# A change to a kernel

A Trainium2 kernel in Tile. Each change is traced through the code before it is run; then its result is given, and at the end why.

## The inputs

From the reference program:

~~~python
kernel_name = 'mk_adj_preln_d2_adj_1024_4aee23'
def setup_inputs(seed: int = 0):
    np.random.seed(seed)
    _w = jnp.asarray
    def _rec_inputs():
        import jax
        import jax.numpy as jnp
        _gk = jax.random.key(seed)
        x = -0.0003929 + 0.9999 * jax.random.normal(jax.random.fold_in(_gk, 1), (32, 512, 1024), jnp.float32)
        _a = jax.random.bernoulli(jax.random.fold_in(_gk, 2), 0.015625, (512, 512))
        _a = jnp.logical_or(_a, jnp.swapaxes(_a, -1, -2))
        _a = jnp.logical_or(_a, jnp.eye(512, dtype=bool))
        _af = _a.astype(jnp.float32)
        _af = _af * jax.random.uniform(jax.random.fold_in(_gk, 3), (512, 512), jnp.float32, 0.05, 0.198159)
        adj = _af
        return x, adj
    x, adj = _rec_inputs()
    def _L0_gnn_setup():
        import jax, jax.numpy as jnp
        import numpy as np
        NEG_SLOPE = 0.01
        key = jax.random.key(seed)
        k1, k2, k3, k4, k5 = jax.random.split(key, 5)
        B, C, N, O = (32, 512, 1024, 512)
        x = jax.random.normal(k1, (B, C, N), dtype=jnp.float32)
        wq = jax.random.normal(k2, (C,), dtype=jnp.float32) * (1.0 / np.sqrt(C))
        wk = jax.random.normal(k3, (C,), dtype=jnp.float32) * (1.0 / np.sqrt(C))
        wm = jax.random.normal(k4, (O, C), dtype=jnp.float32) * (1.0 / np.sqrt(C))
        bm = jax.random.normal(k5, (O,), dtype=jnp.float32) * 0.01
        return {'x': x, 'wq': wq, 'wk': wk, 'wm': wm, 'bm': bm}
    _L0_gnn_all = _L0_gnn_setup()
    _L0_gnn_in = {k: v for k, v in _L0_gnn_all.items() if k in ('wq', 'wk', 'bm', )}
    del _L0_gnn_all
    def _L1_gnn_setup():
        import jax, jax.numpy as jnp
        import numpy as np
        DIM = 199
        K_HOP = 3
        def _khop_support(n, k):
            A = np.eye(n, dtype=np.float64)
            idx = np.arange(n)
            A[idx, (idx + 1) % n] = 1.0
            A[(idx + 1) % n, idx] = 1.0
            S = np.linalg.matrix_power(A, k)
            return (S > 0).astype(np.float32)
        key = jax.random.key(seed)
        kx, kk = jax.random.split(key)
        batch, n, f = (256, DIM, 1024)
        x = jax.random.normal(kx, (batch, n, f), dtype=jnp.float32)
        support = jnp.asarray(_khop_support(n, K_HOP))
        limit = float(np.sqrt(6.0 / (n + n)))
        kernel = jax.random.uniform(kk, (n, n), minval=-limit, maxval=limit, dtype=jnp.float32)
        bias = jnp.zeros((f,), dtype=jnp.float32)
        return {'x': x, 'support': support, 'kernel': kernel, 'bias': bias}
    _L1_gnn_all = _L1_gnn_setup()
    _L1_gnn_in = {k: v for k, v in _L1_gnn_all.items() if k in ('bias', )}
    del _L1_gnn_all
    return {
        "x": x,
        "adj": adj,
        "L0_gnn_wq": _L0_gnn_in["wq"],
        "L0_gnn_wk": _L0_gnn_in["wk"],
        "L0_gnn_bm": _L0_gnn_in["bm"],
        "L1_gnn_bias": _L1_gnn_in["bias"],
    }
~~~

## The kernel

This version passes the check below.

~~~python
from contextlib import ExitStack
import concourse.bass as bass
import concourse.tile as tile
from concourse import mybir
from concourse.bass import ts
from concourse.masks import make_identity, make_lower_triangular, make_upper_triangular
from concourse._compat import with_exitstack
F32 = mybir.dt.float32
BF16 = mybir.dt.bfloat16
U32 = mybir.dt.uint32
AF = mybir.ActivationFunctionType
ALU = mybir.AluOpType
AX = mybir.AxisListType
P = 128
HALF = 512
SLOPE = 0.01
EPS = 1e-5
DATA = 126
SPLIT = 31
ROUND = 12582912.0
FAR = -1.0e30
@with_exitstack
def kernel_body(
    ctx: ExitStack,
    tc: tile.TileContext,
    x: bass.AP,
    adj: bass.AP,
    wq: bass.AP,
    wk: bass.AP,
    bm: bass.AP,
    bias: bass.AP,
    out: bass.AP,
):
    nc = tc.nc
    B, C, N = x.shape
    NC = C // P
    NN = N // P
    NH = N // HALF
    NB = N // DATA + 1
    W = C + 1
    const = ctx.enter_context(tc.tile_pool(name="const", bufs=1))
    xp = ctx.enter_context(tc.tile_pool(name="xp", bufs=4 * NC))
    hp = ctx.enter_context(tc.tile_pool(name="hp", bufs=NC))
    vp = ctx.enter_context(tc.tile_pool(name="vp", bufs=5))
    vsp = ctx.enter_context(tc.tile_pool(name="vsp", bufs=1))
    tp = ctx.enter_context(tc.tile_pool(name="tp", bufs=3))
    gp = ctx.enter_context(tc.tile_pool(name="gp", bufs=2))
    rp = ctx.enter_context(tc.tile_pool(name="rp", bufs=4))
    wp = ctx.enter_context(tc.tile_pool(name="wp", bufs=1))
    sp = ctx.enter_context(tc.tile_pool(name="sp", bufs=2))
    dr = ctx.enter_context(tc.tile_pool(name="dr", bufs=1, space=bass.MemoryType.DRAM))
    ps = ctx.enter_context(tc.tile_pool(name="ps", bufs=2, space=bass.MemoryType.PSUM))
    ps_s = ctx.enter_context(tc.tile_pool(name="ps_s", bufs=1, space=bass.MemoryType.PSUM))
    adjn = gp.tile([P, NC, C], F32, tag="G", name="adjn")
    nc.sync.dma_start(adjn, adj.rearrange("(r p) c -> p r c", p=P))
    wqk = const.tile([P, NC, 2], F32, name="wqk")
    nc.scalar.dma_start(wqk[:, :, 0], wq.rearrange("(c p) -> p c", p=P))
    nc.scalar.dma_start(wqk[:, :, 1], wk.rearrange("(c p) -> p c", p=P))
    bm_sb = const.tile([P, NC], F32, name="bm_sb")
    nc.scalar.dma_start(bm_sb, bm.rearrange("(c p) -> p c", p=P))
    bias_sb = const.tile([P, N], F32, name="bias_sb")
    nc.scalar.dma_start(bias_sb, bias.partition_broadcast(P))
    ident = const.tile([P, P], F32, name="ident")
    make_identity(nc, ident)
    before = const.tile([P, P], F32, name="before")
    make_lower_triangular(nc, before, diag=False)
    mask_b = const.tile([P, P], F32, name="mask_b")
    make_upper_triangular(nc, mask_b, diag=False)
    nc.vector.memset(mask_b[:, 0:1], 1.0)
    mask_a = const.tile([P, P], F32, name="mask_a")
    make_lower_triangular(nc, mask_a, diag=True)
    nc.vector.memset(mask_a[:, 32:33], 1.0)
    ones = const.tile([P, P], F32, name="ones")
    nc.vector.memset(ones, 1.0)
    eps_sb = const.tile([P, 1], F32, name="eps_sb")
    nc.vector.memset(eps_sb, EPS)
    nbm = const.tile([P, NC], F32, name="nbm")
    nc.vector.tensor_scalar(nbm, bm_sb, -1.0, None, ALU.mult)
    vds = [dr.tile([NB * P, W], F32, name=f"vd_{i}") for i in range(2)]
    tds = [dr.tile([NB * P, 2 * W], F32, name=f"td_{i}") for i in range(2)]
    qds = [dr.tile([NN, P], F32, name=f"qd_{i}") for i in range(2)]
    pad = vp.tile([P, W], F32, tag="v", name="pad")
    nc.vector.memset(pad, 0.0)
    nc.vector.memset(pad[:, C : C + 1], FAR)
    for i in range(2):
        for h in range(NB):
            nc.sync.dma_start(vds[i][ts(h, P), :], pad)
    wmT = const.tile([P, NC, C], F32, name="wmT")
    for c in range(NC):
        pt = ps.tile([P, HALF], F32, tag="mm", name=f"pt_{c}")
        for o in range(NC):
            nc.tensor.transpose(pt[:, ts(o, P)], adjn[:, o, ts(c, P)], ident)
        nc.vector.tensor_copy(wmT[:, c, :], pt)
    wsq = const.tile([P, NC, C], F32, name="wsq")
    nc.gpsimd.tensor_tensor(wsq, adjn, adjn, ALU.mult)
    steps = []
    def at(t, f, *args):
        steps.append((t, len(steps), f, args))
    class Batch:
        pass
    def load(s):
        s.x = []
        for c in range(NC):
            t = xp.tile([P, N], F32, tag="x", name=f"x_{s.b}_{c}")
            nc.sync.dma_start(t, x[s.b, ts(c, P), :])
            s.x.append(t)
    def stats(s, layer, c):
        if c == 0:
            s.mv = sp.tile([P, NC, 2], F32, tag=f"mv{layer}", name=f"mv{layer}_{s.b}")
        st = sp.tile([P, NH, 6], F32, tag=f"st{layer}", name=f"st{layer}_{s.b}_{c}")
        for i in range(NH):
            nc.vector.bn_stats(st[:, i, :], s.x[c][:, ts(i, HALF)])
        nc.vector.bn_aggr(s.mv[:, c, :], st.rearrange("p i s -> p (i s)"))
    def norm(s, layer):
        std = sp.tile([P, NC], F32, tag=f"std{layer}", name=f"std{layer}_{s.b}")
        nc.scalar.activation(std, s.mv[:, :, 1], AF.Sqrt, bias=eps_sb)
        s.rstd = sp.tile([P, NC], F32, tag=f"rstd{layer}", name=f"rstd{layer}_{s.b}")
        nc.vector.reciprocal(s.rstd, std)
        s.nmr = sp.tile([P, NC], F32, tag=f"nmr{layer}", name=f"nmr{layer}_{s.b}")
        nc.vector.scalar_tensor_tensor(s.nmr, s.mv[:, :, 0], -1.0, s.rstd, ALU.mult, ALU.mult)
        s.h = []
    def relu(s, layer, c):
        h = hp.tile([P, N], F32, tag=f"h{layer}", name=f"h{layer}_{s.b}_{c}")
        nc.scalar.activation(
            h, s.x[c], AF.Relu, bias=s.nmr[:, c : c + 1], scale=s.rstd[:, c : c + 1]
        )
        s.h.append(h)
        if layer == 0:
            nc.gpsimd.tensor_scalar(
                s.x[c], s.x[c], bm_sb[:, c : c + 1], 1.0, ALU.add, ALU.mult
            )
        else:
            nc.gpsimd.tensor_tensor(s.x[c], s.x[c], bias_sb, ALU.add)
    def scores(s):
        pq = ps_s.tile([P, NN, 2], F32, tag="small", name=f"pq_{s.b}")
        for j in range(NN):
            for c in range(NC):
                nc.tensor.matmul(
                    pq[:, j, :], s.h[c][:, ts(j, P)], wqk[:, c, :],
                    start=(c == 0), stop=(c == NC - 1),
                )
        s.qk = sp.tile([P, 2, NN], F32, tag="qk", name=f"qk_{s.b}")
        nc.vector.tensor_copy(s.qk, pq.rearrange("p j t -> p t j"))
        pr = ps_s.tile([NN, P], F32, tag="small", name=f"pr_{s.b}")
        nc.tensor.transpose(pr, s.qk[:, 0, :], ident)
        qt = sp.tile([NN, P], F32, tag="qt", name=f"qt_{s.b}")
        nc.vector.tensor_copy(qt, pr)
        qd = qds[s.b % 2]
        nc.sync.dma_start(qd, qt)
        s.qrow = wp.tile([P, N], F32, tag="qrow", name=f"qrow_{s.b}")
        nc.sync.dma_start(s.qrow, qd.rearrange("j p -> (j p)").partition_broadcast(P))
    def factors(s):
        qmax = sp.tile([P, 1], F32, tag="qmax", name=f"qmax_{s.b}")
        nc.vector.tensor_reduce(qmax, s.qrow, AX.X, ALU.max)
        s.nq = sp.tile([P, 2], F32, tag="nq", name=f"nq_{s.b}")
        nc.vector.tensor_scalar(s.nq[:, 0:1], qmax, -1.0, None, ALU.mult)
        nc.vector.tensor_scalar(s.nq[:, 1:2], qmax, -SLOPE, None, ALU.mult)
        top = sp.tile([P, NN], F32, tag="top", name=f"top_{s.b}")
        nc.vector.tensor_scalar(top, s.qk[:, 1, :], qmax, 0.0, ALU.add, ALU.max)
        s.B = sp.tile([P, NN], F32, tag="B", name=f"B_{s.b}")
        nc.scalar.activation(s.B, top, AF.Exp, scale=SLOPE - 1.0)
        s.cnt = sp.tile([P, 3, NN], F32, tag="cnt", name=f"cnt_{s.b}")
        s.sgn = sp.tile([P, NN], F32, tag="sgn", name=f"sgn_{s.b}")
    def rank(s, j):
        qc = s.qk[:, 0, j : j + 1]
        junk = wp.tile([P, N], BF16, tag="junk", name=f"junk_{s.b}_{j}")
        first = 0.0
        if j:
            nc.vector.tensor_scalar(
                junk[:, 0 : j * P], s.qrow[:, 0 : j * P], qc, None, ALU.is_le, ALU.add,
                accum_out=s.cnt[:, 0, j : j + 1],
            )
            first = s.cnt[:, 0, j : j + 1]
        nc.vector.tensor_scalar(
            junk[:, j * P :], s.qrow[:, j * P :], qc, first, ALU.is_lt, ALU.add,
            accum_out=s.cnt[:, 1, j : j + 1],
        )
        nc.vector.scalar_tensor_tensor(
            junk[:, ts(j, P)], s.qrow[:, ts(j, P)], qc, before, ALU.is_equal, ALU.mult,
            accum_out=s.cnt[:, 2, j : j + 1],
        )
    def low(s, j):
        junk = wp.tile([P, N], BF16, tag="junk2", name=f"junk2_{s.b}_{j}")
        nc.scalar.activation(
            junk, s.qrow, AF.Sign, bias=s.qk[:, 1, j : j + 1], accum_out=s.sgn[:, j : j + 1]
        )
    def rows_of(rk, name, b):
        t = sp.tile([P, NN], F32, tag="it", name=f"it{name}_{b}")
        nc.vector.tensor_scalar(
            t, rk, 1.0 / DATA, 0.5 / DATA - 0.5, ALU.mult, ALU.add
        )
        nc.vector.tensor_scalar(t, t, ROUND, -ROUND, ALU.add, ALU.add)
        g = sp.tile([P, NN], F32, tag="ig", name=f"ig{name}_{b}")
        nc.vector.scalar_tensor_tensor(g, t, -float(DATA), rk, ALU.mult, ALU.add)
        nc.vector.tensor_scalar(g, g, SPLIT - 0.5, 1.0, ALU.is_gt, ALU.add)
        nc.vector.scalar_tensor_tensor(t, t, 2.0, rk, ALU.mult, ALU.add)
        idx = sp.tile([P, NN], U32, tag=f"idx{name}", name=f"idx{name}_{b}")
        nc.vector.tensor_tensor(idx, t, g, ALU.add)
        return idx
    def to_rows(s):
        rk = sp.tile([P, NN], F32, tag="rk", name=f"rk_{s.b}")
        nc.vector.tensor_tensor(rk, s.cnt[:, 1, :], s.cnt[:, 2, :], ALU.add)
        s.idx = rows_of(rk, "q", s.b)
    def from_rows(s):
        rk = sp.tile([P, NN], F32, tag="rk2", name=f"rk2_{s.b}")
        nc.vector.tensor_scalar(rk, s.sgn, -0.5, N / 2.0, ALU.mult, ALU.add)
        nc.vector.tensor_scalar(rk, rk, ROUND, -ROUND, ALU.add, ALU.add)
        s.idg = rows_of(rk, "r", s.b)
    def value(s, j):
        pv = ps.tile([P, HALF], F32, tag="mm", name=f"pv_{s.b}_{j}")
        for c in range(NC):
            nc.tensor.matmul(
                pv, s.h[c][:, ts(j, P)], wmT[:, c, :], start=(c == 0), stop=(c == NC - 1)
            )
        s.pv[j] = pv
    def spread(s, j):
        v = vp.tile([P, W], F32, tag="v", name=f"v_{s.b}_{j}")
        nc.gpsimd.tensor_copy(v[:, C:W], s.qk[:, 0, j : j + 1])
        nc.scalar.copy(v[:, 0:C], s.pv.pop(j))
        s.v[j] = v
    def scatter(s, j):
        nc.gpsimd.indirect_dma_start(
            vds[s.b % 2][:, :], bass.IndirectOffsetOnAxis(ap=s.idx[:, j : j + 1], axis=0),
            s.v.pop(j)[:, :], None,
        )
    def fetch(s):
        s.vs = vsp.tile([P, NB, W], F32, tag="vs", name=f"vs_{s.b}")
        for h in range(NB):
            g = h // 2 if h % 2 == 0 else NB - 1 - h // 2
            nc.sync.dma_start(s.vs[:, g, :], vds[s.b % 2][ts(g, P), :])
    def weights(s):
        s.w = sp.tile([P, 2, NB], F32, tag="w", name=f"w_{s.b}")
        nc.scalar.activation(s.w[:, 0, :], s.vs[:, :, C], AF.Exp, bias=s.nq[:, 0:1])
        nc.scalar.activation(
            s.w[:, 1, :], s.vs[:, :, C], AF.Exp, bias=s.nq[:, 1:2], scale=SLOPE
        )
        e = sp.tile([P, 2, NB], F32, tag="e", name=f"e_{s.b}")
        nc.vector.memset(e, 0.0)
        for h in range(NB - 2, -1, -1):
            nc.vector.tensor_tensor(
                e[:, 0, h : h + 1], e[:, 0, h + 1 : h + 2], s.w[:, 0, h + 1 : h + 2], ALU.add
            )
        for h in range(1, NB):
            nc.vector.tensor_tensor(
                e[:, 1, h : h + 1], e[:, 1, h - 1 : h], s.w[:, 1, h - 1 : h], ALU.add
            )
        pd = ps_s.tile([P, 2, NB], F32, tag="small", name=f"pd_{s.b}")
        for k, mask in enumerate((mask_a, mask_b)):
            nc.tensor.matmul(pd[:, k, :], mask, s.w[:, k, :], start=True, stop=False)
            nc.tensor.matmul(pd[:, k, :], ones, e[:, k, :], start=False, stop=True)
        s.den = sp.tile([P, 2, NB], F32, tag="den", name=f"den_{s.b}")
        nc.vector.tensor_copy(s.den, pd)
        nc.gpsimd.memset(s.vs[32:33, NB - 1, 0:C], 0.0)
        nc.gpsimd.memset(s.vs[0:1, 0, 0:C], 0.0)
    def stationary(s, i):
        s.sm[i] = []
        for k, (mask, h, row) in enumerate(((mask_a, NB - 1 - i, 32), (mask_b, i, 0))):
            m = sp.tile([P, P], F32, tag="sm", name=f"sm_{s.b}_{i}_{k}", bufs=6)
            nc.vector.tensor_scalar(
                m, mask, s.w[:, k, h : h + 1], ident[:, row : row + 1], ALU.mult, ALU.add
            )
            s.sm[i].append(m)
    def scan(s, i):
        s.pt[i] = []
        for k, h in enumerate((NB - 1 - i, i)):
            p = ps.tile([P, C], F32, tag="sc", name=f"sc_{s.b}_{i}_{k}", bufs=3)
            nc.tensor.matmul(p, s.sm[i][k], s.vs[:, h, 0:C], start=True, stop=True)
            s.pt[i].append(p)
        s.sm.pop(i)
    def sums(s, i):
        for k, h in enumerate((NB - 1 - i, i)):
            t = tp.tile([P, W], F32, tag="t", name=f"t_{s.b}_{i}_{k}")
            if k == 0:
                nc.vector.tensor_copy(t[:, 0:C], s.pt[i][k])
            else:
                nc.scalar.copy(t[:, 0:C], s.pt[i][k])
            if i < NB - 1:
                row, to = (32, h - 1) if k == 0 else (0, h + 1)
                nc.gpsimd.tensor_copy(s.vs[row : row + 1, to, 0:C], t[row : row + 1, 0:C])
            nc.gpsimd.tensor_copy(t[:, C:W], s.den[:, k, h : h + 1])
            nc.sync.dma_start(tds[s.b % 2][ts(h, P), k * W : (k + 1) * W], t)
        s.pt.pop(i)
    def gather(s, j):
        if j % 4 == 0:
            s.g[j // 4] = gp.tile([P, 4, 2 * W], F32, tag="G", name=f"g_{s.b}_{j // 4}")
        nc.gpsimd.indirect_dma_start(
            s.g[j // 4][:, j % 4, :], None,
            tds[s.b % 2][:, :], bass.IndirectOffsetOnAxis(ap=s.idg[:, j : j + 1], axis=0),
        )
    def share(s, i):
        g = s.g[i]
        bb = s.B[:, 4 * i : 4 * i + 4]
        den = sp.tile([P, 4], F32, tag="dn", name=f"dn_{s.b}_{i}")
        nc.vector.tensor_tensor(den, g[:, :, 2 * W - 1], bb, ALU.mult)
        nc.vector.tensor_tensor(den, den, g[:, :, W - 1], ALU.add)
        rd = sp.tile([P, 2, 4], F32, tag="rd", name=f"rd_{s.b}_{i}")
        nc.vector.reciprocal(rd[:, 0, :], den)
        nc.vector.tensor_tensor(rd[:, 1, :], rd[:, 0, :], bb, ALU.mult)
        s.r[i] = []
        for j in range(4):
            r = rp.tile([P, C], F32, tag="r", name=f"r_{s.b}_{i}_{j}")
            nc.scalar.mul(r, g[:, j, 0:C], rd[:, 0, j : j + 1])
            nc.vector.scalar_tensor_tensor(
                r, g[:, j, W : W + C], rd[:, 1, j : j + 1], r, ALU.mult, ALU.add
            )
            s.r[i].append(r)
    def turn(s, i, o):
        pt = ps.tile([P, HALF], F32, tag="tr", name=f"tr_{s.b}_{i}_{o}")
        for j in range(4):
            nc.tensor.transpose(pt[:, ts(j, P)], s.r[i][j][:, ts(o, P)], ident)
        xh = s.x[o][:, ts(i, HALF)]
        nc.vector.scalar_tensor_tensor(xh, pt, nbm[:, o : o + 1], xh, ALU.max, ALU.add)
    def propagate(s, c, i):
        pg = ps.tile([P, HALF], F32, tag="mm", name=f"pg_{s.b}_{c}_{i}")
        for r in range(NC):
            nc.tensor.matmul(
                pg, wsq[:, r, ts(c, P)], s.h[r][:, ts(i, HALF)],
                start=(r == 0), stop=(r == NC - 1),
            )
        s.pg[c, i] = pg
    def finish(s, c, i):
        xh = s.x[c][:, ts(i, HALF)]
        nc.vector.tensor_tensor(xh, xh, s.pg.pop((c, i)), ALU.add)
        if i == NH - 1:
            nc.sync.dma_start(out[s.b, ts(c, P), :], s.x[c])
    T = 76.0
    for b in range(B):
        s = Batch()
        s.b, s.pv, s.v, s.sm, s.pt, s.g, s.r, s.pg = b, {}, {}, {}, {}, {}, {}, {}
        t0 = b * T
        at(t0 - 65, load, s)
        for c in range(NC):
            at(t0 - 52 + 3 * c, stats, s, 0, c)
            at(t0 - 30 + 2 * c, relu, s, 0, c)
        at(t0 - 38, norm, s, 0)
        at(t0 - 17, scores, s)
        at(t0 - 8, factors, s)
        for j in range(NN):
            at(t0 - 7 + 2 * j, rank, s, j)
            at(t0 - 6 + 2 * j, low, s, j)
            at(t0 + 5 * j, value, s, j)
            at(t0 + 5 * j + 4.5, spread, s, j)
            at(t0 + max(5 * j + 5.5, 11 + j), scatter, s, j)
        at(t0 + 9, to_rows, s)
        at(t0 + 11, from_rows, s)
        at(t0 + 46, fetch, s)
        at(t0 + 66, weights, s)
        for i in range(NB):
            at(t0 + 70 + 4.5 * i, stationary, s, i)
            at(t0 + 76.1 + 4.5 * i, scan, s, i)
            at(t0 + 78.5 + 4.5 * i, sums, s, i)
        for j in range(NN):
            at(t0 + 118 + 1.5 * j, gather, s, j)
        for i in range(2):
            at(t0 + 126 + 7 * i, share, s, i)
            for o in range(NC):
                at(t0 + 132 + 7 * i + o, turn, s, i, o)
        for c in range(NC):
            at(t0 + 152 + 2 * c, stats, s, 1, c)
            at(t0 + 162 + 2 * c, relu, s, 1, c)
        at(t0 + 160, norm, s, 1)
        for c in range(NC):
            for i in range(NH):
                u = 2 * c + i
                at(t0 + 195 + 4.1 * u, propagate, s, c, i)
                at(t0 + 199 + 4.1 * u, finish, s, c, i)
    steps.sort(key=lambda e: e[:2])
    with tc.manual_schedule():
        for _, _, f, args in steps:
            f(*args)
_INS = ["x", "adj", "L0_gnn_wq", "L0_gnn_wk", "L0_gnn_bm", "L1_gnn_bias"]
def kernel(**inputs):
    import numpy as _np
    import concourse.bacc as _bacc
    import concourse.tile as _tile
    from concourse import mybir as _mybir
    from concourse.bass_utils import run_bass_kernel_spmd as _run
    nc = _bacc.Bacc("TRN2", target_bir_lowering=False, num_devices=1)
    arrays, args = {}, []
    for name in _INS:
        a = _np.ascontiguousarray(inputs[name])
        arrays[f"in_{name}_dram"] = a
        args.append(
            nc.dram_tensor(f"in_{name}_dram", a.shape, _mybir.dt.from_np(a.dtype), kind="ExternalInput").ap()
        )
    shape = inputs["x"].shape
    args.append(nc.dram_tensor("out_0_dram", shape, _mybir.dt.float32, kind="ExternalOutput").ap())
    with _tile.TileContext(nc) as tc:
        kernel_body(tc, *args)
    r = _run(nc, [arrays], core_ids=[0])
    return r.results[0]["out_0_dram"]
~~~

## The check

Each version is built for the chip and then run in the instruction-level simulator with its race detector on. The run must end, and the outputs must be finite and agree with the reference within bounds. A version can fail by a data race, a semaphore race, a deadlock, NaN or inf, wrong values, a read of memory that it has not written, or a refusal by the build. The simulator fills memory that was never written with NaN and refuses most reads of bytes that still belong to an earlier tile. Tile gives a tile its slot at its first write; tiles of one tag take their slots in the order in which the code first writes them, while other ready work may be reordered; a deadlock over slots is found when the kernel is built. The race detector takes semaphore waits and drains, with what follows from them, as order. Queue order serves between TensorE's matmuls and transposes, except in the row-tile case below; on another engine it does not order a compute instruction's write after an earlier compute instruction's read, whatever the distance. It also counts as data races, when nothing orders them, two engines on one PSUM bank and 32-partition quadrant, reads included; two matmuls from different row tiles of one tiling mode into one bank and quadrant; and two Pool instructions in which different Q7 cores both read or both write the same 16 partitions, the cores being counted from each operand's start partition. A wait on an engine's compute instruction covers its earlier compute instructions. Most reads of SBUF or PSUM bytes last written under another tensor's name are refused, padding included.

## Change 1, to the kernel above

~~~diff
--- before.py
+++ after.py
@@ -17,8 +17,10 @@
 EPS = 1e-5
 DATA = 126
 SPLIT = 31
+QUAD = 32
 ROUND = 12582912.0
 FAR = -1.0e30
+ORDER = (4, 3, 5, 2, 6, 1, 7, 0, 8)
 @with_exitstack
 def kernel_body(
     ctx: ExitStack,
@@ -37,15 +39,16 @@
     NN = N // P
     NH = N // HALF
     NB = N // DATA + 1
+    NQ = N * QUAD // P
     W = C + 1
     const = ctx.enter_context(tc.tile_pool(name="const", bufs=1))
-    xp = ctx.enter_context(tc.tile_pool(name="xp", bufs=4 * NC))
+    xp = ctx.enter_context(tc.tile_pool(name="xp", bufs=5))
+    yp = ctx.enter_context(tc.tile_pool(name="yp", bufs=7))
     hp = ctx.enter_context(tc.tile_pool(name="hp", bufs=NC))
     vp = ctx.enter_context(tc.tile_pool(name="vp", bufs=5))
-    vsp = ctx.enter_context(tc.tile_pool(name="vsp", bufs=1))
-    tp = ctx.enter_context(tc.tile_pool(name="tp", bufs=3))
+    vsp = ctx.enter_context(tc.tile_pool(name="vsp", bufs=5))
+    tp = ctx.enter_context(tc.tile_pool(name="tp", bufs=4))
     gp = ctx.enter_context(tc.tile_pool(name="gp", bufs=2))
-    rp = ctx.enter_context(tc.tile_pool(name="rp", bufs=4))
     wp = ctx.enter_context(tc.tile_pool(name="wp", bufs=1))
     sp = ctx.enter_context(tc.tile_pool(name="sp", bufs=2))
     dr = ctx.enter_context(tc.tile_pool(name="dr", bufs=1, space=bass.MemoryType.DRAM))
@@ -53,7 +56,8 @@
     ps_s = ctx.enter_context(tc.tile_pool(name="ps_s", bufs=1, space=bass.MemoryType.PSUM))
     adjn = gp.tile([P, NC, C], F32, tag="G", name="adjn")
     nc.sync.dma_start(adjn, adj.rearrange("(r p) c -> p r c", p=P))
-    wqk = const.tile([P, NC, 2], F32, name="wqk")
+    wqk = const.tile([P, NC, QUAD], F32, name="wqk")
+    nc.vector.memset(wqk, 0.0)
     nc.scalar.dma_start(wqk[:, :, 0], wq.rearrange("(c p) -> p c", p=P))
     nc.scalar.dma_start(wqk[:, :, 1], wk.rearrange("(c p) -> p c", p=P))
     bm_sb = const.tile([P, NC], F32, name="bm_sb")
@@ -78,7 +82,7 @@
     nc.vector.tensor_scalar(nbm, bm_sb, -1.0, None, ALU.mult)
     vds = [dr.tile([NB * P, W], F32, name=f"vd_{i}") for i in range(2)]
     tds = [dr.tile([NB * P, 2 * W], F32, name=f"td_{i}") for i in range(2)]
-    qds = [dr.tile([NN, P], F32, name=f"qd_{i}") for i in range(2)]
+    qds = [dr.tile([P // QUAD, NQ], F32, name=f"qd_{i}") for i in range(2)]
     pad = vp.tile([P, W], F32, tag="v", name="pad")
     nc.vector.memset(pad, 0.0)
     nc.vector.memset(pad[:, C : C + 1], FAR)
@@ -104,6 +108,14 @@
             t = xp.tile([P, N], F32, tag="x", name=f"x_{s.b}_{c}")
             nc.sync.dma_start(t, x[s.b, ts(c, P), :])
             s.x.append(t)
+    def reload(s):
+        s.x = []
+        for c in range(NC):
+            t = yp.tile([P, N], F32, tag="y", name=f"y_{s.b}_{c}")
+            nc.sync.dma_start(t, x[s.b, ts(c, P), :])
+            s.x.append(t)
+    def shift(s, c):
+        nc.gpsimd.tensor_scalar(s.x[c], s.x[c], bm_sb[:, c : c + 1], 1.0, ALU.add, ALU.mult)
     def stats(s, layer, c):
         if c == 0:
             s.mv = sp.tile([P, NC, 2], F32, tag=f"mv{layer}", name=f"mv{layer}_{s.b}")
@@ -120,35 +132,39 @@
         nc.vector.scalar_tensor_tensor(s.nmr, s.mv[:, :, 0], -1.0, s.rstd, ALU.mult, ALU.mult)
         s.h = []
     def relu(s, layer, c):
-        h = hp.tile([P, N], F32, tag=f"h{layer}", name=f"h{layer}_{s.b}_{c}")
+        h = hp.tile(
+            [P, N], F32, tag=f"h{layer}", name=f"h{layer}_{s.b}_{c}", bufs=NC + 1 - layer
+        )
         nc.scalar.activation(
             h, s.x[c], AF.Relu, bias=s.nmr[:, c : c + 1], scale=s.rstd[:, c : c + 1]
         )
         s.h.append(h)
-        if layer == 0:
-            nc.gpsimd.tensor_scalar(
-                s.x[c], s.x[c], bm_sb[:, c : c + 1], 1.0, ALU.add, ALU.mult
-            )
-        else:
+        if layer == 1:
             nc.gpsimd.tensor_tensor(s.x[c], s.x[c], bias_sb, ALU.add)
     def scores(s):
-        pq = ps_s.tile([P, NN, 2], F32, tag="small", name=f"pq_{s.b}")
-        for j in range(NN):
-            for c in range(NC):
+        pq = ps_s.tile([P, NQ], F32, tag="small", name=f"pq_{s.b}")
+        for c in range(NC):
+            for g in range(P // QUAD):
                 nc.tensor.matmul(
-                    pq[:, j, :], s.h[c][:, ts(j, P)], wqk[:, c, :],
+                    pq[ts(g, QUAD), :], wqk[:, c, :], s.h[c][:, ts(g, NQ)],
                     start=(c == 0), stop=(c == NC - 1),
                 )
+        s.qr = sp.tile([P, NQ], F32, tag="qr", name=f"qr_{s.b}", bufs=1)
+        nc.vector.tensor_copy(s.qr, pq)
+        qd = qds[s.b % 2]
+        nc.sync.dma_start(qd, s.qr[0:P:QUAD, :])
+        s.qrow = wp.tile([P, N], F32, tag="qrow", name=f"qrow_{s.b}")
+        nc.sync.dma_start(s.qrow, qd.rearrange("g n -> (g n)").partition_broadcast(P))
+    def columns(s):
+        pr = ps_s.tile([P, NQ // P, P], F32, tag="small", name=f"pr_{s.b}")
+        for i in range(NQ // P):
+            nc.tensor.transpose(pr[:, i, :], s.qr[:, ts(i, P)], ident)
         s.qk = sp.tile([P, 2, NN], F32, tag="qk", name=f"qk_{s.b}")
-        nc.vector.tensor_copy(s.qk, pq.rearrange("p j t -> p t j"))
-        pr = ps_s.tile([NN, P], F32, tag="small", name=f"pr_{s.b}")
-        nc.tensor.transpose(pr, s.qk[:, 0, :], ident)
-        qt = sp.tile([NN, P], F32, tag="qt", name=f"qt_{s.b}")
-        nc.vector.tensor_copy(qt, pr)
-        qd = qds[s.b % 2]
-        nc.sync.dma_start(qd, qt)
-        s.qrow = wp.tile([P, N], F32, tag="qrow", name=f"qrow_{s.b}")
-        nc.sync.dma_start(s.qrow, qd.rearrange("j p -> (j p)").partition_broadcast(P))
+        for t in range(2):
+            nc.vector.tensor_copy(
+                s.qk[:, t, :].rearrange("p (g i) -> p g i", i=NQ // P),
+                pr.rearrange("p i (g r) -> p g i r", r=QUAD)[:, :, :, t],
+            )
     def factors(s):
         qmax = sp.tile([P, 1], F32, tag="qmax", name=f"qmax_{s.b}")
         nc.vector.tensor_reduce(qmax, s.qrow, AX.X, ALU.max)
@@ -224,16 +240,22 @@
             s.v.pop(j)[:, :], None,
         )
     def fetch(s):
-        s.vs = vsp.tile([P, NB, W], F32, tag="vs", name=f"vs_{s.b}")
-        for h in range(NB):
-            g = h // 2 if h % 2 == 0 else NB - 1 - h // 2
-            nc.sync.dma_start(s.vs[:, g, :], vds[s.b % 2][ts(g, P), :])
+        for i in range(0, NB, 3):
+            t = vsp.tile([P, 3, W], F32, tag="vs", name=f"vs_{s.b}_{i}")
+            for n in range(3):
+                h = ORDER[i + n]
+                s.vs[h] = t[:, n, :]
+                nc.sync.dma_start(t[:, n, :], vds[s.b % 2][ts(h, P), :])
+            s.vq.append(t[:, :, C])
     def weights(s):
         s.w = sp.tile([P, 2, NB], F32, tag="w", name=f"w_{s.b}")
-        nc.scalar.activation(s.w[:, 0, :], s.vs[:, :, C], AF.Exp, bias=s.nq[:, 0:1])
-        nc.scalar.activation(
-            s.w[:, 1, :], s.vs[:, :, C], AF.Exp, bias=s.nq[:, 1:2], scale=SLOPE
-        )
+        q = sp.tile([P, NB], F32, tag="q", name=f"q_{s.b}")
+        for i, t in enumerate(s.vq):
+            for n in range(3):
+                h = ORDER[3 * i + n]
+                nc.vector.tensor_copy(q[:, h : h + 1], t[:, n : n + 1])
+        nc.scalar.activation(s.w[:, 0, :], q, AF.Exp, bias=s.nq[:, 0:1])
+        nc.scalar.activation(s.w[:, 1, :], q, AF.Exp, bias=s.nq[:, 1:2], scale=SLOPE)
         e = sp.tile([P, 2, NB], F32, tag="e", name=f"e_{s.b}")
         nc.vector.memset(e, 0.0)
         for h in range(NB - 2, -1, -1):
@@ -250,8 +272,8 @@
             nc.tensor.matmul(pd[:, k, :], ones, e[:, k, :], start=False, stop=True)
         s.den = sp.tile([P, 2, NB], F32, tag="den", name=f"den_{s.b}")
         nc.vector.tensor_copy(s.den, pd)
-        nc.gpsimd.memset(s.vs[32:33, NB - 1, 0:C], 0.0)
-        nc.gpsimd.memset(s.vs[0:1, 0, 0:C], 0.0)
+        nc.gpsimd.memset(s.vs[NB - 1][32:33, 0:C], 0.0)
+        nc.gpsimd.memset(s.vs[0][0:1, 0:C], 0.0)
     def stationary(s, i):
         s.sm[i] = []
         for k, (mask, h, row) in enumerate(((mask_a, NB - 1 - i, 32), (mask_b, i, 0))):
@@ -264,19 +286,16 @@
         s.pt[i] = []
         for k, h in enumerate((NB - 1 - i, i)):
             p = ps.tile([P, C], F32, tag="sc", name=f"sc_{s.b}_{i}_{k}", bufs=3)
-            nc.tensor.matmul(p, s.sm[i][k], s.vs[:, h, 0:C], start=True, stop=True)
+            nc.tensor.matmul(p, s.sm[i][k], s.vs[h][:, 0:C], start=True, stop=True)
             s.pt[i].append(p)
         s.sm.pop(i)
     def sums(s, i):
         for k, h in enumerate((NB - 1 - i, i)):
             t = tp.tile([P, W], F32, tag="t", name=f"t_{s.b}_{i}_{k}")
-            if k == 0:
-                nc.vector.tensor_copy(t[:, 0:C], s.pt[i][k])
-            else:
-                nc.scalar.copy(t[:, 0:C], s.pt[i][k])
+            nc.scalar.copy(t[:, 0:C], s.pt[i][k])
             if i < NB - 1:
                 row, to = (32, h - 1) if k == 0 else (0, h + 1)
-                nc.gpsimd.tensor_copy(s.vs[row : row + 1, to, 0:C], t[row : row + 1, 0:C])
+                nc.gpsimd.tensor_copy(s.vs[to][row : row + 1, 0:C], t[row : row + 1, 0:C])
             nc.gpsimd.tensor_copy(t[:, C:W], s.den[:, k, h : h + 1])
             nc.sync.dma_start(tds[s.b % 2][ts(h, P), k * W : (k + 1) * W], t)
         s.pt.pop(i)
@@ -298,7 +317,7 @@
         nc.vector.tensor_tensor(rd[:, 1, :], rd[:, 0, :], bb, ALU.mult)
         s.r[i] = []
         for j in range(4):
-            r = rp.tile([P, C], F32, tag="r", name=f"r_{s.b}_{i}_{j}")
+            r = g[:, j, 0:C]
             nc.scalar.mul(r, g[:, j, 0:C], rd[:, 0, j : j + 1])
             nc.vector.scalar_tensor_tensor(
                 r, g[:, j, W : W + C], rd[:, 1, j : j + 1], r, ALU.mult, ALU.add
@@ -323,47 +342,52 @@
         nc.vector.tensor_tensor(xh, xh, s.pg.pop((c, i)), ALU.add)
         if i == NH - 1:
             nc.sync.dma_start(out[s.b, ts(c, P), :], s.x[c])
-    T = 76.0
+    T = 80.0
     for b in range(B):
         s = Batch()
         s.b, s.pv, s.v, s.sm, s.pt, s.g, s.r, s.pg = b, {}, {}, {}, {}, {}, {}, {}
+        s.vs, s.vq = {}, []
         t0 = b * T
-        at(t0 - 65, load, s)
-        for c in range(NC):
-            at(t0 - 52 + 3 * c, stats, s, 0, c)
-            at(t0 - 30 + 2 * c, relu, s, 0, c)
-        at(t0 - 38, norm, s, 0)
-        at(t0 - 17, scores, s)
-        at(t0 - 8, factors, s)
+        at(t0 - 18, load, s)
+        for c in range(NC):
+            at(t0 + 0 + 3 * c, stats, s, 0, c)
+            at(t0 + 32 + 2.6 * c, relu, s, 0, c)
+        at(t0 + 16, norm, s, 0)
+        at(t0 + 45, scores, s)
+        at(t0 + 48, columns, s)
+        at(t0 + 66, factors, s)
         for j in range(NN):
-            at(t0 - 7 + 2 * j, rank, s, j)
-            at(t0 - 6 + 2 * j, low, s, j)
-            at(t0 + 5 * j, value, s, j)
-            at(t0 + 5 * j + 4.5, spread, s, j)
-            at(t0 + max(5 * j + 5.5, 11 + j), scatter, s, j)
-        at(t0 + 9, to_rows, s)
-        at(t0 + 11, from_rows, s)
-        at(t0 + 46, fetch, s)
-        at(t0 + 66, weights, s)
+            at(t0 + 67 + 3.2 * j, rank, s, j)
+            at(t0 + 67 + 3.2 * j, low, s, j)
+            at(t0 + 80 + 4.4 * j, value, s, j)
+            at(t0 + 84.5 + 4.4 * j, spread, s, j)
+            at(t0 + 96 + max(1.5 * j, 4.4 * j - 9), scatter, s, j)
+        at(t0 + 93, to_rows, s)
+        at(t0 + 95, from_rows, s)
+        at(t0 + 125, fetch, s)
+        at(t0 + 150, weights, s)
         for i in range(NB):
-            at(t0 + 70 + 4.5 * i, stationary, s, i)
-            at(t0 + 76.1 + 4.5 * i, scan, s, i)
-            at(t0 + 78.5 + 4.5 * i, sums, s, i)
+            at(t0 + 153 + 8.2 * i, stationary, s, i)
+            at(t0 + 160 + 8.2 * i, scan, s, i)
+            at(t0 + 162 + 8.2 * i, sums, s, i)
+        at(t0 + 230, reload, s)
         for j in range(NN):
-            at(t0 + 118 + 1.5 * j, gather, s, j)
+            at(t0 + 240 + 1.5 * j, gather, s, j)
+        for c in range(NC):
+            at(t0 + 246 + 2 * c, shift, s, c)
         for i in range(2):
-            at(t0 + 126 + 7 * i, share, s, i)
+            at(t0 + 260 + 9 * i, share, s, i)
             for o in range(NC):
-                at(t0 + 132 + 7 * i + o, turn, s, i, o)
-        for c in range(NC):
-            at(t0 + 152 + 2 * c, stats, s, 1, c)
-            at(t0 + 162 + 2 * c, relu, s, 1, c)
-        at(t0 + 160, norm, s, 1)
+                at(t0 + 265 + 9 * i + 1.5 * o, turn, s, i, o)
+        for c in range(NC):
+            at(t0 + 276 + 3 * c, stats, s, 1, c)
+            at(t0 + 290 + 2.6 * c, relu, s, 1, c)
+        at(t0 + 288, norm, s, 1)
         for c in range(NC):
             for i in range(NH):
                 u = 2 * c + i
-                at(t0 + 195 + 4.1 * u, propagate, s, c, i)
-                at(t0 + 199 + 4.1 * u, finish, s, c, i)
+                at(t0 + 302 + 4.4 * u, propagate, s, c, i)
+                at(t0 + 306 + 4.4 * u, finish, s, c, i)
     steps.sort(key=lambda e: e[:2])
     with tc.manual_schedule():
         for _, _, f, args in steps:
~~~

### Trace

1. Hunks in order.
- Constants: adds `QUAD = 32`, `ORDER`, and `NQ = 1024*32//128 = 256`.
- Pools: `xp` 16 to 5, new `yp` 7, `vsp` 1 to 5 (tiles of 3 blocks), `tp` 3 to 4, `rp` removed.
- `wqk` becomes [128,4,32], zeroed, with columns 0 and 1 loaded. `qds` becomes [4,256].
- New `reload` and `shift`. `relu` uses 5 slots for `h0` and 4 for `h1`.
- `scores` writes four 32-partition strips; new `columns` transposes `s.qr`.
- `fetch`, `weights`, `scan` and `sums` use a dict of block views; `sums` copies out of PSUM only on ScalarE.
- `share` writes its result into `g`.
- Schedule: `T = 80`, and every offset moves.

2. SBUF per partition, padded to 32 B.
- const: 512+32+4096+2560+32+32+16384 = 23648.
- x 20480, y 28672, h0 20480, h1 16384, v 5*2080 = 10400, vs 5*6176 = 30880.
- t 8320, G 2*16416 = 32832, wp 8192, sp about 6720.
- The sum is 207008. The limit is about 208 KiB, so about 5,800 B remain.
- PSUM: mm 2, sc 3, tr 2, small 1 = 8 banks. Both fit.

3. `scores`: do the four interleaved groups clear one another? Output `pq[ts(g, QUAD), :]` starts at 0, 32, 64, 96 with M=32 and K=128, N=256 (1 KiB, one bank). The Trainium skill's PSUM page says a start flag clears only the bank in the quadrants written, so groups in different quadrants are independent. All use the full row range, so no two row tiles meet. Closed by the `ts(g, QUAD)` output. Rows 2..31 of a strip come from the memset of `wqk`, so they are finite.

4. Layout. `pq[32g+r, n]` holds score r of node 256g+n. `s.qr[0:P:QUAD, :]` is a DMA source whose dim 0 steps 32 partitions. The compute-engine rule of one-row steps does not cover it, and the partition still comes from dim 0. It gives [4,256], matching `qd`; `"g n -> (g n)"` restores node order. In `columns`, `pr[p,i,32g+r] = qr[32g+r,128i+p]`, which is node 128(2g+i)+p, so j = 2g+i. The destination `"p (g i) -> p g i"` agrees: g=0,i=0 gives j=0, g=1,i=1 gives j=3, g=3,i=1 gives j=7. Values agree.

5. `fetch`: `ORDER` covers 0..8 once in groups {4,3,5}, {2,6,1}, {7,0,8}. `weights` copies `t[:, n : n + 1]` to `q[:, h]`, so all nine columns are written before `Exp`. Slots: the next fetch is at t0+205. The first tile is last used by scan 5 at 160+41 = 201. Two tiles remain live and three slots are free. Closed.

6. `share` in place: `r = g[:, j, 0:C]`. The ScalarE multiply reads and writes the same elements, and the VectorE add does likewise. Column W-1 (denominator) lies outside 0:C. Tile orders the pair. `turn` reads r before G is reused at t0+320. Closed.

7. Slots under `manual_schedule`. What reordering is permitted there? Its body is not printed. The earlier kernel gives a bound: `share(1)` at 133 takes `r` slots freed by `turn(0,3)` at 135. That works with each engine in code order, because PE can run the late transposes while ScalarE waits. So allocation ahead of a release is accepted if it crosses engines harmlessly. Each tag is tested on that per-engine order.

8. Tags in order: x is loaded at -18 and last read at 39.8, with the next load at 62. h0 is written at 32..39.8 and last read at 110.8, next at 112. h1 is last read at 332.8, next at 370. v: spread 5 is at 106.5, scatter 0 at 96. `idxr`: last gather 250.5, reuse by batch b+2 at 255. mm: value 1 at 84.4 waits for spread 0 at 84.5, which is on ScalarE and needs nothing later from PE. All close.

9. Tag y, 7 slots. `reload` of batch 1 is at 80+230 = 310. Batch 0 holds four tiles; `y_1_0..2` take the other three. `y_1_3` needs a slot of batch 0. The earliest release is `y_0_0`, after `finish(0,0,1)` at 306+4.4 = 310.4, which issues `nc.sync.dma_start(out[s.b, ts(c, P), :], s.x[c])`. Both DMAs are on the sync queue, and the load comes first in code order. The load waits for a store queued behind it: a cycle in per-engine order.

10. Tag B, `sp` with bufs=2. `s.B` is written in `factors` at t0+66 by `nc.scalar.activation(s.B, top, ...)`. Its last reads are in `share` at t0+260 and t0+269. Batch 2 runs `factors` at 160+66 = 226, as the third tile on two slots, so it needs `B_0` released. In the old schedule this was -8+152 = 144 against a last read at 133, so it closed. Now the release is 43 units later in code order.

11. Does anything before that release need ScalarE? `sums(0,8)` is at 162+65.6 = 227.6 and runs `nc.scalar.copy(t[:, 0:C], s.pt[i][k])` after the batch-2 activation. Its DMA fills the last blocks of `tds[0]`. `gather(0)` at 240 reads the whole of `tds[0]`, and `share(0)` at 260 reads the gathered `g` along with `B_0`. The cycle is: activation B_2 waits for share(0), share for gather, gather for sums(0,8), and sums for ScalarE behind activation B_2. No engine crossing escapes it.

12. Remaining sp tags. `nq` is read at 150, reused at 226. `den` is last read at 227.6, reused at 310. `qk` is last read at about 115, reused at 208. `cnt` and `sgn` are finished by 95. `w` is last read at 218.6. These close. `tds` and `vds` alternate with ample distance: sums of batch 2 start at 322, after gather 0 ends at 250.5.

13. Weighing. Arithmetic, layout, PSUM and space hold. Two slot inversions close on their own engine: B (ScalarE, batches 0 and 2) and y (sync queue, batches 0 and 1). B is met first in code order, at 226. Both vanish only if `manual_schedule` lets blocked instructions be overtaken on the same engine, which no printed line shows; that is the residual chance of a pass. The forecast is a deadlock over slots found at build time.

Verdict before the run: it deadlocks (chance of passing: 13 in 100).

### Result

The version deadlocked.

~~~text
DeadlockException: Deadlock detected!
Tile B_2_953 (needed by I-954, InstActivation from kernel.py::177) is waiting for a slot of tag 'B' of pool 'sp' (bufs=2); all of that tag's slots are held by B_0_265, B_1_513.
If the tiles on a line above must be live at the same time, raise bufs= for their tag or give some of them another tag.
  line 412, in kernel: with _tile.TileContext(nc) as tc:
~~~

## Why change 1 failed

Another version passed the same check. Against the failing version:

~~~diff
--- before.py
+++ after.py
@@ -108,12 +108,10 @@
             t = xp.tile([P, N], F32, tag="x", name=f"x_{s.b}_{c}")
             nc.sync.dma_start(t, x[s.b, ts(c, P), :])
             s.x.append(t)
-    def reload(s):
-        s.x = []
-        for c in range(NC):
-            t = yp.tile([P, N], F32, tag="y", name=f"y_{s.b}_{c}")
-            nc.sync.dma_start(t, x[s.b, ts(c, P), :])
-            s.x.append(t)
+    def reload(s, c):
+        t = yp.tile([P, N], F32, tag="y", name=f"y_{s.b}_{c}")
+        nc.sync.dma_start(t, x[s.b, ts(c, P), :])
+        s.x[c] = t
     def shift(s, c):
         nc.gpsimd.tensor_scalar(s.x[c], s.x[c], bm_sb[:, c : c + 1], 1.0, ALU.add, ALU.mult)
     def stats(s, layer, c):
@@ -173,7 +171,7 @@
         nc.vector.tensor_scalar(s.nq[:, 1:2], qmax, -SLOPE, None, ALU.mult)
         top = sp.tile([P, NN], F32, tag="top", name=f"top_{s.b}")
         nc.vector.tensor_scalar(top, s.qk[:, 1, :], qmax, 0.0, ALU.add, ALU.max)
-        s.B = sp.tile([P, NN], F32, tag="B", name=f"B_{s.b}")
+        s.B = sp.tile([P, NN], F32, tag="B", name=f"B_{s.b}", bufs=4)
         nc.scalar.activation(s.B, top, AF.Exp, scale=SLOPE - 1.0)
         s.cnt = sp.tile([P, 3, NN], F32, tag="cnt", name=f"cnt_{s.b}")
         s.sgn = sp.tile([P, NN], F32, tag="sgn", name=f"sgn_{s.b}")
@@ -210,7 +208,7 @@
         nc.vector.scalar_tensor_tensor(g, t, -float(DATA), rk, ALU.mult, ALU.add)
         nc.vector.tensor_scalar(g, g, SPLIT - 0.5, 1.0, ALU.is_gt, ALU.add)
         nc.vector.scalar_tensor_tensor(t, t, 2.0, rk, ALU.mult, ALU.add)
-        idx = sp.tile([P, NN], U32, tag=f"idx{name}", name=f"idx{name}_{b}")
+        idx = sp.tile([P, NN], U32, tag=f"idx{name}", name=f"idx{name}_{b}", bufs=3)
         nc.vector.tensor_tensor(idx, t, g, ALU.add)
         return idx
     def to_rows(s):
@@ -370,11 +368,11 @@
             at(t0 + 153 + 8.2 * i, stationary, s, i)
             at(t0 + 160 + 8.2 * i, scan, s, i)
             at(t0 + 162 + 8.2 * i, sums, s, i)
-        at(t0 + 230, reload, s)
         for j in range(NN):
             at(t0 + 240 + 1.5 * j, gather, s, j)
         for c in range(NC):
-            at(t0 + 246 + 2 * c, shift, s, c)
+            at(t0 + 232 + 4 * c, reload, s, c)
+            at(t0 + 250 + 3 * c, shift, s, c)
         for i in range(2):
             at(t0 + 260 + 9 * i, share, s, i)
             for o in range(NC):
~~~

The message reports that activation I-954 needs `B_2` while both slots of tag `B` are held by `B_0` and `B_1`. Change 1 moved `factors` to `t0 + 66` and `share` to `t0 + 260 + 9 * i`, but left `B` on the two slots of `sp`. Batch 2 therefore writes `s.B` at 160 + 66 = 226, while batch 0 last reads it, through `bb`, in `share` at 269. In code order the release stands 43 units after the request.

The release also depends on ScalarE work behind that activation. `nc.scalar.copy(t[:, 0:C], s.pt[i][k])` of `sums(0,8)` stands at 227.6; its rows of `tds[0]` feed the gathers from 240, which feed `share`. The message names the tile and its holders; this chain is the likely rest of the cycle.

The rule comes from the stated check and the message: a tile takes its slot at its first write, and tiles of one tag are first written in code order. The passing kernel had `factors` at 152 - 8 = 144, after the last read at 133.

The repair's `bufs=4` on `B` cures it: `B_2` and `B_3` find free slots, and `B_4` at 386 follows the release at 269. By this count three slots would do (not run).

On a chip. The build stops while the instructions are being ordered, so no program exists and nothing reaches a chip.

The trace in hindsight. The forecast was right. Steps 10 and 11 decided it: 226 against 269, with `sums(0,8)` at 227.6 between them, and the message names the same tile and holders. Step 7 rests on the unprinted body of `manual_schedule`; the result settles that the blocked activation was not passed in a way that freed its slot.

Step 9's second fault, `y_1_3` requested at 310 before the store at 310.4, is not named by the message and was not run alone. The passing version does not have it: the per-tile `reload` at `t0 + 232 + 4 * c` requests `y_1_3` at 324.

To carry over. When a change stretches a pipeline across more batches, recount for every tag, small [P, NN] tiles included, the time of the write that needs the reused slot against the holder's last read. Then check whether that read depends on work queued behind the waiting write.
